# A change to a kernel

A Trainium2 kernel in raw Bass for eight cores. Each change is traced through the code before it is run; then its result is given, and at the end why.

## The inputs

The reference program's inputs, by name, type and shape, before any split over the cores:

~~~text
x: float32 [4, 128, 1024]
ctx_2048: float32 [4, 2048, 1024]
mask_BxSxS2_ff0: float32 [4, 128, 2048]
L0_xattn_Wq: float32 [1024, 1024]
L0_xattn_bq: float32 [1024]
L0_xattn_Wk: float32 [1024, 1024]
L0_xattn_bk: float32 [1024]
L0_xattn_Wv: float32 [1024, 1024]
L0_xattn_bv: float32 [1024]
L0_attn_Wq: float32 [1024, 1024]
L0_attn_Wk: float32 [1024, 1024]
L0_attn_Wv: float32 [1024, 1024]
L0_attn_Wo: float32 [1024, 1024]
L0_attn_rms_w: float32 [1024]
L0_ffn_w_gate: float32 [4096, 1024]
L0_ffn_w_up: float32 [4096, 1024]
L0_ffn_w_down: float32 [1024, 4096]
L0_ffn_ln_weight: float32 [4096]
~~~

## The kernel

This version passes the check below. Parts that the changes do not touch are left out, as marked.

~~~python
import math
from contextlib import ExitStack
import numpy as np
import concourse.bass as bass
from concourse import mybir
ALU = mybir.AluOpType
ACT = mybir.ActivationFunctionType
F32 = mybir.dt.float32
BF16 = mybir.dt.bfloat16
FP8 = mybir.dt.float8e4
I16 = mybir.dt.int16
AX = mybir.AxisListType
CORES = 8
NB = 4
P = 128
OWN = NB * P // CORES
E = 1024
EB = E // P
# ... lines 19 to 21 left out
BT = 512 // P
VT = KO // P
I = 4096
IH = I // 2
IC = IH // 512
NH = 16
HD = E // NH
# ... lines 29 to 33 left out
ULK = 3 * EB + VT
ULQ, ULV, UWO = ULK + 8, ULK + 16, ULK + 24
UNITS = ULK + 32
LOADS = [*UC[0:2], *UQ, *UC[2:4], *UK[0:4], *UC[4:8], *UK[4:8], *UC[8:12], *UV[0:4], *UC[12:], *UV[4:8], *range(ULK, UNITS)]
R, RL = 8, 4
# ... lines 39 to 48 left out
SLOT, TURN, LAST = ring_slots()
# ... lines 50 to 59 left out
ROUNDED = {"exp": 2, "keys": (4, 5, 6, 8), "merged": 12, "maximum": 15, "context": NG, "values": UP + 10,
           "decay": UP + 9, "scores": UP + 15, "norm": UP + 15, "output": DOWN,
           "hidden": DOWN + 3}
TERNARY = {"keys": (3, 4, 5, 7), "merged": 9, "maximum": 12, "context": NG, "values": UP + 8,
           "decay": UP + 8, "scores": UP + 10, "output": DOWN, "exp": 2, "hidden": DOWN + 2}
# ... lines 65 to 72 left out
def dma_order():
    before = list(zip(GATE_BEFORE + UP_BEFORE + DOWN_BEFORE, FFN_ORDER))
    order = []
    for n in range(UNITS + 1):
        order += [("f", f) for b, f in before if b == n]
        order += [("a", k) for k in LOADS[n:n + 1]]
    return order
ORDER = dma_order()
MASK_AFTER = (UC[3], UC[3], UC[7], UC[11])
def rounds_on_act(r):
# ... lines 83 to 89 stand in the diff
        def at(name, kib, shape, dt):
            return nc.alloc_sbuf_tensor_at(name, shape, dt, offset=base + int(kib * KIB))
        def f_room(f):
# ... lines 93 to 98 left out
        raw = [at(f"ffn_raw{f}", f_room(f), [P, 2048], F32) for f in range(NF)]
        w16 = [at(f"w16_{f}", f_room(f), [P, 2, 2048], I16)[:, :, 0:1024] for f in range(NF)]
        tern = [at(f"tern{f}", f_room(f - f % NG + f % NG // 4) + (2, 6, 0, 4)[f % 4], [P, 2, 1024], FP8) for f in range(DOWN)]
        tern += [at(f"tern{f}", f_room(f), [P, 2, 2048], BF16)[:, :, 0:1024] for f in range(DOWN, NF)]
        ring = [at(f"ring{s}", 128 + 4 * s, [P, 1024], F32) for s in range(R)]
        keysT = at("keysT", 188, [P, EB, 512], F32)
        x = at("x", 160, [P, E], F32)
        xT = at("xT", 164, [P, EB, P], F32)
        vnew = at("vnew", 32, [P, E], F32)
        stage = at("stage", 172, [P, E], F32)
        ktok = at("ktok", 172, [P, E], F32)
        qT = at("qT", 176, [P, EB, P], F32)
        pT = at("pT", 180, [P, BT, P], F32)
        junk = at("junk", 186, [P, 2048], FP8)
# ... lines 113 to 130 stand in the diff
        xqT = at("xqT", 184, [P, EB, OWN], BF16)
        hq16 = at("hq16", 24, [P, IH], I16)
        hqb = at("hqb", 28, [P, IH], BF16)
        hqT = at("hqT", 160, [P, IH // P, P], BF16)
        at_small = [204 * KIB]
        def small(name, shape, dt=F32):
            n = int(np.prod(shape[1:])) * (2 if dt in (BF16, I16) else 4)
            t = at(name, at_small[0] / KIB, shape, dt)
            at_small[0] += (n + 31) // 32 * 32
            return t
        ident = small("ident", [P, P])
# ... lines 142 to 155 stand in the diff
        rsum = small("rsum", [P, KB])
# ... lines 157 to 178 stand in the diff
            return ps[0:rows, b:b + 2, :].rearrange("p b c -> p (b c)")
        def sem(name):
            return es.enter_context(nc.semaphore(name))
        x_landed = sem("x_landed")
        ident_landed = sem("ident_landed")
# ... lines 184 to 186 left out
        rot_landed = sem("rot_landed")
# ... lines 188 to 190 left out
        ring_landed = [sem(f"ring_landed{s}") for s in range(R)]
        ffn_landed = [sem(f"ffn_landed{s}") for s in range(NG)]
        out_landed = sem("out_landed")
# ... lines 194 to 199 stand in the diff
        unit_used = sem("unit_used")
        tx_done = sem("tx_done")
        tq_done = sem("tq_done")
# ... lines 203 to 206 left out
        own_done = sem("own_done")
# ... lines 208 to 214 left out
        spread_done = sem("spread_done")
# ... lines 216 to 227 left out
        exp_done = sem("exp_done")
        alpha_done = sem("alpha_done")
        pT_ready = sem("pT_ready")
# ... lines 231 to 237 stand in the diff
        lqT_done = sem("lqT_done")
        v_act, v_dve = sem("v_act"), sem("v_dve")
        a_evac = sem("a_evac")
# ... lines 241 to 248 stand in the diff
        abs_act, abs_dve = sem("abs_act"), sem("abs_dve")
        tot_ready = sem("tot_ready")
        scales = sem("scales")
# ... lines 252 to 263 left out
        y_done = sem("y_done")
        def wait_unit(eng, k):
            eng.wait_ge(ring_landed[SLOT[k]], 16 * TURN[k])
# ... lines 267 to 272 left out
        def _(sp):
            sp.dma_start(x[:], x_in).then_inc(x_landed, 16)
            sp.dma_start(ident[:], ident_in).then_inc(ident_landed, 16)
            def source(k):
                for first, units in enumerate((UQ, UK, UV)):
                    if k in units:
                        return wx[EB * first + units.index(k)]
                return ctx[UC.index(k)] if k < ULK else wl[k - ULK]
            for kind, n in ORDER:
                if kind == "a":
                    if LAST[n] is not None:
                        sp.wait_ge(unit_used, LAST[n] + 1)
                    sp.dma_start(ring[SLOT[n]][:], source(n)).then_inc(ring_landed[SLOT[n]], 16)
                else:
                    m, u = divmod(n, NG)
                    if m == 1 and u < 2:
                        sp.wait_ge(scores_done, KB)
                    elif m == 1 and u < FIRST_UP + 1:
                        sp.wait_ge(pv_done, 1)
                    elif m == 1:
                        sp.wait_ge(ternary, u + 1)
                    elif m == 2 and u < OVER_UP:
                        sp.wait_ge(ternary, UP + FIRST_UP + u + 1)
                    elif m == 2 and u < OVER_UP + 2:
                        sp.wait_ge(unit_used, UNITS)
                    elif m == 2:
                        sp.wait_ge(gate_done, u - OVER_UP - 1)
                    sp.dma_start(raw[n][:], wf[n]).then_inc(ffn_landed[n % NG], 16)
                if (kind, n) == ("a", UQ[-1]):
                    sp.dma_start(bias[:], bqk).then_inc(bias_landed, 16)
                for b, mark in enumerate(MASK_AFTER):
                    if (kind, n) == ("a", mark):
                        if b >= 2:
                            sp.wait_ge(pt_done, b - 1)
                        sp.dma_start(sc[:, b % 2, :], mask[:, 512 * b:512 * b + 512]).then_inc(mask_landed[b % 2], 16)
                if (kind, n) == ("a", UV[-1]):
# ... lines 309 to 322 stand in the diff
            nc.gpsimd.memset(ones[:], 1.0).then_inc(consts_made, 1)
# ... lines 324 to 333 stand in the diff
                    pool.wait_ge(rstd_ready, n)
                nc.gpsimd.tensor_scalar(vpe[:], v, scale, eps, ALU.mult, ALU.add).then_inc(pchain, 1)
                pool.wait_ge(pchain, n + 2)
                nc.gpsimd.tensor_tensor(rstd[:, n:n + 1], vpe[:], mhalf[:], ALU.pow).then_inc(rstd_ready, 1)
        @block.scalar
        def _(act):
            done = {"abs": 0, "round": 0, "sums": 0}
# ... lines 341 to 345 left out
            def sum_abs(upto):
                for f in FFN_ORDER[done["abs"]:upto]:
                    if sums_on_act(f):
                        wait_ffn(act, f)
                        done["sums"] += 1
                        junk_free(abs_act, done["sums"])
                        nc.scalar.activation(junk[:], raw[f][:], ACT.Abs, accum_out=absacc[:, f:f + 1],
                                             saturate=False).then_inc(abs_act, 1)
                done["abs"] = max(done["abs"], upto)
            def round_weights(upto):
                for r in range(done["round"], upto):
# ... lines 357 to 360 left out
                    nc.scalar.activation(w16[r], raw[r][:].rearrange("p (h c) -> p h c", h=2), ACT.Copy, scale=wscale[:, m:m + 1]).then_inc(round_act, 1)
                done["round"] = max(done["round"], upto)
            def take_tokens(n):
                act.wait_ge(tx_done, 2 * n + 1)
                nc.scalar.copy(xT[:, 0:4, :].rearrange("p c t -> p (c t)"), ps[:, 4, :]).then_inc(xT_act, 1)
            def take_keys(t, b=4):
                cols = slice(t % BT * P, t % BT * P + P)
                act.wait_ge(keys_transposed, 2 * t + 1)
                if t < VT:
                    ins = nc.scalar.copy(keysT[:, 0:4, cols], ps[:, b, :].rearrange("p (c t) -> p c t", c=4))
                else:
                    for c in range(4):
                        ins = nc.scalar.activation(keysT[:, c, cols], ps[:, 4, c * P:(c + 1) * P], ACT.Identity,
                                                   bias=bias[:, EB + c:EB + c + 1])
# ... lines 375 to 378 left out
            act.wait_ge(unit_used, UQ[-1] + 1)
            nc.scalar.copy(stage[:, 0:512], ps[:, 2, :]).then_inc(q_act, 1)
# ... lines 381 to 387 left out
            for b in range(KB):
# ... lines 389 to 392 left out
                nc.scalar.activation(sc[:, b % 2, :], sc[:, b % 2, :], ACT.Exp, bias=negmax[:, b:b + 1],
                                     accum_out=rsum[:, b:b + 1]).then_inc(exp_done, 1)
                if b:
                    nc.scalar.activation(alpha[:, b:b + 1], kmax[:, b - 1:b], ACT.Exp, bias=negmax[:, b:b + 1]).then_inc(alpha_done, 1)
                if b == 1:
                    act.wait_ge(unit_used, UK[-1] + 1)
                    nc.scalar.copy(ktok[:, 0:512], ps[:, 0, :]).then_inc(k_act, 1)
# ... lines 400 to 406 left out
                        take_keys(BT * (b + 1) + j)
                        if b == MEAN_BLOCK:
                            round_weights(ROUNDED["keys"][j])
# ... lines 410 to 416 stand in the diff
            act.wait_ge(ltk_done, 1)
# ... lines 418 to 440 stand in the diff
            for ic in range(IC):
# ... lines 442 to 452 stand in the diff
                if ic >= 2:
                    act.wait_ge(hw_done, ic - 1)
                    act.wait_ge(hsq_done, ic - 1)
                act.wait_ge(gate_done, ic + 1)
                nc.scalar.activation(hid[:, ic % 2, :], ps[:, ic, :], ACT.Silu, scale=scg[:]).then_inc(silu_done, 1)
# ... lines 458 to 460 left out
                nc.scalar.activation(junk[:, 0:512], hid[:, ic % 2, :], ACT.Square,
                                     accum_out=hss[:, ic:ic + 1], saturate=False).then_inc(hsq_done, 1)
            round_weights(ROUNDED["hidden"])
            for m in (0, 2):
                cols = slice(512 * m, 512 * m + 512)
                act.wait_ge(hscale_done, 1)
                nc.scalar.activation(hq16[:, cols], hw[:, cols], ACT.Copy, scale=hsc[:]).then_inc(hq16_act, 1)
            act.wait_ge(thq_done, 1)
            nc.scalar.copy(hqT[:, 0:8, :].rearrange("p c t -> p (c t)"), ps[:, 3, :].bitcast(BF16)).then_inc(hqT_act, 1)
# ... lines 470 to 472 left out
        def _(dve):
            count = [0]
            done = {"abs": 0, "round": 0}
            def link(ins):
                count[0] += 1
                ins.then_inc(chain, 1)
                dve.wait_ge(chain, count[0])
            def sum_abs(upto):
                for f in FFN_ORDER[done["abs"]:upto]:
                    if not sums_on_act(f):
                        wait_ffn(dve, f)
                        nc.vector.tensor_reduce(absacc[:, f:f + 1], raw[f][:], AX.X, ALU.add,
                                                apply_absolute_value=True).then_inc(abs_dve, 1)
                done["abs"] = max(done["abs"], upto)
            def mean_sum(m):
# ... lines 488 to 491 left out
                nc.vector.tensor_reduce(tot[:, m:m + 1], absacc[:, NG * m:NG * m + NG], AX.X, ALU.add).then_inc(tot_ready, 1)
            def mean_take(m):
                dve.wait_ge(mean_done, m + 1)
                link(nc.vector.tensor_scalar(wmean[:, m:m + 1], ps[:, MEAN_BANK[m], 0:1], 1.0 / (I * E), 1e-5,
                                             ALU.mult, ALU.max))
# ... lines 497 to 503 left out
            def make_ternary(upto):
                for r in range(done["round"], upto):
                    m, n = divmod(r, NG)
                    scale = wscale[:, m:m + 1]
# ... lines 508 to 518 left out
            def layer_stats(src):
                for h in range(2):
                    ins = nc.vector.bn_stats(stats[:, h, :], src[:, 512 * h:512 * h + 512])
                link(ins)
                nc.vector.bn_aggr(mv[:], stats[:].rearrange("p h s -> p (h s)")).then_inc(var_ready, 1)
# ... lines 524 to 526 left out
            def take_tokens(n):
                dve.wait_ge(tx_done, 2 * n + 2)
                nc.vector.tensor_copy(xT[:, 4:8, :].rearrange("p c t -> p (c t)"), ps[:, 5, :]).then_inc(xT_dve, 1)
            dve.wait_ge(x_landed, 16)
            layer_stats(x)
            dve.wait_ge(ident_landed, 16)
            nc.vector.tensor_copy(identb[:], ident[:]).then_inc(consts_made, 1)
            normalise(stage[:], x[:], 0).then_inc(normed, 1)
            take_tokens(0)
            def take_keys(t, b=4):
                cols = slice(t % BT * P, t % BT * P + P)
# ... lines 538 to 547 left out
            dve.wait_ge(unit_used, UQ[-1] + 1)
            nc.vector.tensor_copy(stage[:, 512:E], ps[:, 3, :]).then_inc(q_dve, 1)
# ... lines 550 to 556 left out
            for b in range(KB):
# ... lines 558 to 564 left out
                link(nc.vector.tensor_reduce(kmax[:, b:b + 1], block_sc, AX.X, ALU.max))
                if b:
                    link(nc.vector.tensor_tensor(kmax[:, b:b + 1], kmax[:, b:b + 1], kmax[:, b - 1:b], ALU.max))
                nc.vector.tensor_scalar(negmax[:, b:b + 1], kmax[:, b:b + 1], -1.0, None, ALU.mult).then_inc(max_done, 1)
                if b == 1:
                    dve.wait_ge(unit_used, UK[-1] + 1)
                    nc.vector.tensor_copy(ktok[:, 512:E], ps[:, 1, :]).then_inc(k_dve, 1)
# ... lines 572 to 574 left out
                if b == KB - 1:
                    make_ternary(TERNARY["maximum"])
                    dve.wait_ge(bv_landed, 16)
                    dve.wait_ge(unit_used, UV[-1] + 1)
                    for h in range(2):
                        half = slice(512 * h, 512 * h + 512)
                        nc.vector.tensor_tensor(vnew[:, half], ps[:, h, :], vnew[:, half], ALU.add).then_inc(vnew_done, 1)
                dve.wait_ge(pt_done, b + 1)
                nc.vector.tensor_copy(pT[:].rearrange("p c t -> p (c t)"), ps[:, 7, :]).then_inc(pT_ready, 1)
                if b < KB - 1:
# ... lines 585 to 588 left out
                    dve.wait_ge(unit_used, UC[BT * b + BT - 1] + 1)
                    if b:
                        dve.wait_ge(alpha_done, b)
                        dve.wait_ge(merged, b)
                        nc.vector.scalar_tensor_tensor(octx[:], octx[:], alpha[:, b:b + 1], pair(2), ALU.mult, ALU.add).then_inc(merged, 1)
                    else:
                        nc.vector.tensor_copy(octx[:], pair(2)).then_inc(merged, 1)
# ... lines 596 to 599 left out
            for b in range(1, KB):
                before = rsum[:, 0:1] if b == 1 else den[:, b - 1:b]
                link(nc.vector.scalar_tensor_tensor(den[:, b:b + 1], before, alpha[:, b:b + 1], rsum[:, b:b + 1], ALU.mult, ALU.add))
            link(nc.vector.reciprocal(rinv[:, 0:1], den[:, KB - 1:KB]))
            link(nc.vector.tensor_tensor(rinv[:, 1:2], rinv[:, 0:1], alpha[:, KB - 1:KB], ALU.mult))
            dve.wait_ge(merged, KB - 1)
            link(nc.vector.scalar_tensor_tensor(x[:], octx[:], rinv[:, 1:2], x[:], ALU.mult, ALU.add))
            make_ternary(TERNARY["context"])
            dve.wait_ge(pv_done, 1)
            for h in range(2):
                cols = slice(512 * h, 512 * h + 512)
                nc.vector.scalar_tensor_tensor(x[:, cols], ps[:, 2 + h, :], rinv[:, 0:1], x[:, cols],
                                               ALU.mult, ALU.add).then_inc(x_added, 1)
            dve.wait_ge(x_added, 2)
# ... lines 614 to 643 stand in the diff
            dve.wait_ge(unit_used, UWO)
            nc.vector.tensor_copy(vtok[:, 512:E], ps[:, 1, :]).then_inc(v_dve, 1)
            make_ternary(TERNARY["decay"])
            dve.wait_ge(decay_landed, 16)
            for par in range(2):
                dve.wait_ge(a_done, par + 1)
# ... lines 650 to 679 stand in the diff
            dve.wait_ge(lnb_done, IC)
            sum_abs(SUMMED["products"])
            def hidden(ic):
                cols = slice(512 * ic, 512 * ic + 512)
                dve.wait_ge(up_done, ic + 1)
                dve.wait_ge(silu_done, ic + 1)
                nc.vector.scalar_tensor_tensor(hid[:, ic % 2, :], ps[:, 4 + ic, :], scu[:], hid[:, ic % 2, :],
                                               ALU.mult, ALU.mult).then_inc(hid_done, 1)
# ... lines 688 to 690 left out
                nc.vector.tensor_tensor(hw[:, cols], hid[:, ic % 2, :], lnb[:, cols], ALU.mult).then_inc(hw_done, 1)
                dve.wait_ge(hw_done, ic + 1)
                return nc.vector.tensor_reduce(hmax[:, ic:ic + 1], hw[:, cols], AX.X, ALU.max, apply_absolute_value=True)
# ... lines 694 to 698 left out
            link(ins)
            nc.vector.tensor_reduce(hst[:, 1:2], hmax[:], AX.X, ALU.max)
            dve.wait_ge(hsq_done, IC)
            nc.vector.tensor_reduce(hst[:, 0:1], hss[:], AX.X, ALU.add).then_inc(hst_ready, 1)
            dve.wait_ge(swap_done, 1)
            dve.wait_ge(hst_ready, 1)
            nc.vector.tensor_tensor(hsum[:], hst[:, 0:1], ps[:, 1, 0:1], ALU.add).then_inc(var_ready, 1)
            link(nc.vector.tensor_tensor(amax[:, 1:2], hst[:, 1:2], ps[:, 1, 1:2], ALU.max))
            round_ahead(ROUNDED_ON_DVE[2][0])
            dve.wait_ge(rstd_ready, 5)
            link(nc.vector.tensor_scalar(amax[:, 1:2], amax[:, 1:2], rstd[:, 4:5], 1e-5, ALU.mult, ALU.max))
            link(nc.vector.reciprocal(s127[:, 1:2], amax[:, 1:2]))
            nc.vector.scalar_tensor_tensor(hsc[:], s127[:, 1:2], 127.0, rstd[:, 4:5], ALU.mult, ALU.mult).then_inc(hscale_done, 1)
            dve.wait_ge(hscale_done, 1)
            for m in (1, 3):
                cols = slice(512 * m, 512 * m + 512)
                nc.vector.tensor_scalar(hq16[:, cols], hw[:, cols], hsc[:], 127.0, ALU.mult, ALU.min).then_inc(hq16_dve, 1)
            for m in range(4):
                cols = slice(512 * m, 512 * m + 512)
# ... lines 718 to 721 left out
                nc.vector.tensor_scalar(hqb[:, cols], hq16[:, cols], -128.0, 127.0, ALU.max, ALU.min).then_inc(hq_done, 1)
            make_ternary(TERNARY["hidden"])
            dve.wait_ge(thq_done, 2)
# ... lines 725 to 733 stand in the diff
                pe.wait_ge(normed, n + 1)
                for c in range(EB):
                    ins = nc.tensor.transpose(ps[:, 4 + c // 4, (c % 4) * P:(c % 4 + 1) * P],
                                              stage[:, c * P:(c + 1) * P], ident[:])
# ... lines 738 to 741 left out
            def project(units, b, chunks, lhs):
                for c in chunks:
                    wait_unit(pe, units[c])
                    for h in range(2):
# ... lines 746 to 751 stand in the diff
                    if c % 4 == 3:
                        ins.then_inc(done, 1)
            def transpose_keys(t, b=4):
# ... lines 755 to 762 left out
                transpose_features(ring[SLOT[UC[t]]] if t < VT else ktok, b, keys_transposed)
            def scores(b):
                pe.wait_ge(keysT_act, BT * (b + 1))
                pe.wait_ge(keysT_dve, BT * (b + 1))
                for c in range(EB):
                    ins = nc.tensor.matmul(ps[:, 6, :], qT[:, c, :], keysT[:, c, :], start=(c == 0), stop=(c == EB - 1))
                ins.then_inc(scores_done, 1)
            def block_values(b):
                pe.wait_ge(exp_done, b + 1)
                for c in range(BT):
                    ins = nc.tensor.transpose(ps[:, 7, c * P:(c + 1) * P], sc[:, b % 2, c * P:(c + 1) * P], ident[:])
                ins.then_inc(pt_done, 1)
                for c in range(BT):
# ... lines 776 to 784 left out
                    values = ring[SLOT[UC[t]]] if t < VT else vnew
# ... lines 786 to 788 left out
                    if t < VT:
                        ins.then_inc(unit_used, 1)
# ... lines 791 to 795 left out
            pe.wait_ge(ident_landed, 16)
# ... lines 797 to 799 left out
            project(UQ, 2, range(EB), xT)
# ... lines 801 to 809 left out
            for b, (units, chunks) in enumerate(((UK, range(0, 4)), (UK, range(4, 8)), (UV, range(0, 4)), (UV, range(4, 8)))):
# ... lines 811 to 813 left out
                if units is UV and chunks[0] == 0:
                    pe.wait_ge(k_act, 1)
                    pe.wait_ge(k_dve, 1)
                project(units, 0, chunks, xT)
                if b == MEAN_BLOCK:
                    pe.wait_ge(scales, 1)
# ... lines 820 to 841 stand in the diff
            pe.wait_ge(lqT_done, 1)
            pe.wait_ge(scales, 2)
            for par in range(2):
                rows = slice(HD * par, HD * par + HD)
                for hp in range(NH // 2):
                    ins = nc.tensor.matmul(ps[:, (5, 2)[par], hp * OWN:(hp + 1) * OWN], lkT[rows, hp, :], lqT[rows, hp, :],
                                           start=True, stop=True)
                ins.then_inc(a_done, 1)
# ... lines 850 to 880 stand in the diff
                for c in range(EB):
                    f = first + 4 * ic + c // 2
                    pe.wait_ge(ternary, f + 1)
                    for t in range(2):
                        ins = nc.tensor.matmul(ps[OWN * t:OWN * t + OWN, b + ic, :], xqT[:, c, :],
                                               tern[f][:, c % 2, 512 * t:512 * t + 512], start=(c == 0), stop=(c == EB - 1))
                ins.then_inc(done, 1)
            pe.wait_ge(lnb_done, IC)
            for ic in range(IC):
# ... lines 890 to 896 stand in the diff
                pe.wait_ge(hq_done, 2 * m + 2)
                for c in range(8):
                    j = 8 * m + c
                    ins = nc.tensor.transpose(ps[:, 3 + m, :].bitcast(BF16)[:, c * P:(c + 1) * P], hqb[:, j * P:(j + 1) * P], identb[:])
# ... lines 901 to 903 left out
            for ib in range(I // P):
# ... lines 905 to 907 left out
                for h in range(2):
                    ins = nc.tensor.matmul(ps[OWN * h:OWN * h + OWN, 2, :], hqT[:, j, OWN * t:OWN * t + OWN], tern[f][:, ib % 2, 512 * h:512 * h + 512],
                                           start=(ib == 0), stop=(ib == I // P - 1))
            ins.then_inc(down_done, 1)
def _constants(half):
    own = np.arange(OWN * half, OWN * half + OWN)
    order = np.concatenate([own, np.arange(OWN * (1 - half), OWN * (1 - half) + OWN)])
    freq = (1.0 / 1024.0) ** np.linspace(0.0, 1.0, HD // 4, dtype=np.float32)
    freq = np.concatenate([freq.astype(np.float32), np.zeros(HD // 4, np.float32)])
    theta = order.astype(np.float32)[:, None] * freq[None, :]
# ... lines 918 to 923 stand in the diff
    diff = own[None, :] - order[:, None]
# ... lines 925 to 931 stand in the diff
        for ic in range(IC):
            rows[t, ic, ic, t] = 1.0
    return rows.reshape(2 * IC, IC * P)
def kernel(**inputs):
    import concourse.bacc as _bacc
    from concourse.bass_utils import run_bass_kernel_spmd as _run
    a = {k: np.asarray(v) for k, v in inputs.items()}
    ctx = a["ctx_2048"]
    def rows(w_io):
        return w_io.reshape(EB, P, E)
    def hidden_units(w):
        return w.reshape(2, IC, 512, EB // 2, 2, P).transpose(1, 3, 5, 4, 0, 2).reshape(NG, P, 2048)
    down = a["L0_ffn_w_down"].T.reshape(NG, 2, P, E).transpose(0, 2, 1, 3).reshape(NG, P, 2048)
    shared = {
        "wx": np.concatenate([rows(a[f"L0_xattn_W{n}"].T) for n in "qkv"]),
        "bqk": np.concatenate([a[f"L0_xattn_b{n}"].reshape(EB, P) for n in "qk"]).T,
        "bv": a["L0_xattn_bv"],
        "wl": np.concatenate([rows(a[f"L0_attn_W{n}"]) for n in "kqvo"]),
        "wf": np.concatenate([hidden_units(a["L0_ffn_w_gate"]), hidden_units(a["L0_ffn_w_up"]), down]),
        "lnw_in": np.stack([a["L0_ffn_ln_weight"].reshape(2 * IC, 512), _spread()], axis=1),
        "rmsw": a["L0_attn_rms_w"].reshape(EB, P).T,
        "ident_in": np.eye(P, dtype=np.float32),
# ... lines 954 to 973 stand in the diff
        maps.append({k: one[k] if k in one else shared[k] for k in names})
    nc = _bacc.Bacc("TRN2", target_bir_lowering=False, num_devices=CORES)
    args = [nc.dram_tensor(k, maps[0][k].shape, F32, kind="ExternalInput").ap() for k in names]
    out = nc.dram_tensor("out", (OWN, E), F32, kind="ExternalOutput").ap()
    build(nc, *args, out)
    r = _run(nc, maps, core_ids=list(range(CORES)))
    return np.stack([np.concatenate([r.results[2 * b]["out"], r.results[2 * b + 1]["out"]]) for b in range(NB)])
~~~

## The check

Each version is built for the chip and then run in the instruction-level simulator with its race detector on. The run must end, and the outputs must be finite and agree with the reference within bounds. A version can fail by a data race, a semaphore race, a deadlock, NaN or inf, wrong values, a read of memory that it has not written, or a refusal by the build. The simulator fills memory that was never written with NaN and refuses most reads of bytes that still belong to an earlier tile.

## Change 1, to the kernel above

~~~diff
--- before.py
+++ after.py
@@ -83,7 +83,7 @@
     return r % NG not in ROUNDED_ON_DVE[r // NG]
 def sums_on_act(f):
     return f % NG not in SUMMED_ON_DVE[f // NG]
-def build(nc, x_in, mask, ctx, wx, bqk, bv, wl, wf, lnw_in, rmsw, rot_cos, rot_sin, decay, ident_in, swap_in, out):
+def build(nc, x_in, mask, ctx, wx, bqk, bv, wl, wf, lnw_in, rmsw, rot_in, decay, ident_in, swap_in, out):
     es = ExitStack()
     with es:
         base = (nc.sbuf_base + 31) // 32 * 32
@@ -113,18 +113,18 @@
         octx = at("octx", 168, [P, E], F32)
         sc = at("sc", 182, [P, 2, 512], F32)
         rot1 = at("rot1", 180, [P, E], F32)
-        otok = at("otok", 164, [P, E], F32)
+        otok = at("otok", 164, [P, E // 2], F32)
         asb = at("asb", 160, [P, 2, 512], F32)
-        xd = at("xd", 168, [P, E], F32)
+        xd = at("xd", 168, [P, E // 2], F32)
         rot2 = at("rot2", 172, [P, E], F32)
-        oT = at("oT", 172, [P, EB, P], F32)
+        oT = at("oT", 172, [P, EB, OWN], F32)
         lkT = at("lkT", 176, [P, EB, P], F32)
         vtok = at("vtok", 180, [P, E], F32)
         lqT = at("lqT", 184, [P, EB, OWN], F32)
-        xn3 = at("xn3", 160, [P, E], F32)
+        xn3 = at("xn3", 160, [P, E // 2], F32)
         hw = at("hw", 160, [P, IH], F32)
-        xq16 = at("xq16", 172, [P, E], I16)
-        xqb = at("xqb", 174, [P, E], BF16)
+        xq16 = at("xq16", 172, [P, E // 2], I16)
+        xqb = at("xqb", 174, [P, E // 2], BF16)
         hid = at("hid", 172, [P, 2, 512], F32)
         lnw = at("lnw", 164, [2 * IC, 2, 512], F32)
         lnb = at("lnb", 176, [P, IH], F32)
@@ -142,14 +142,11 @@
         swap = small("swap", [P, P])
         identb = small("identb", [P, P], BF16)
         ones = small("ones", [P, P])
-        cosT = small("cosT", [P, HD])
-        sinT = small("sinT", [P, HD])
+        rot = small("rot", [P, 4, HD])
         bias = small("bias", [P, 2 * EB])
         wrms = small("wrms", [P, EB])
-        mhalf = small("mhalf", [P, 1])
         stats = small("stats", [P, 2, 6])
         mv = small("mv", [P, 2])
-        vpe = small("vpe", [P, 1])
         rstd = small("rstd", [P, 5])
         kmax = small("kmax", [P, KB])
         negmax = small("negmax", [P, KB])
@@ -157,22 +154,17 @@
         alpha = small("alpha", [P, KB])
         den = small("den", [P, KB])
         rinv = small("rinv", [P, 2])
-        ssq = small("ssq", [P, 1])
         absacc = small("absacc", [P, NF])
         tot = small("tot", [P, 3])
         wmean = small("wmean", [P, 3])
         wscale = small("wscale", [P, 3])
         amax = small("amax", [P, 2])
         s127 = small("s127", [P, 2])
-        isx = small("isx", [P, 1])
-        scg = small("scg", [P, 1])
-        scu = small("scu", [P, 1])
         hss = small("hss", [P, IC])
         hmax = small("hmax", [P, IC])
         hst = small("hst", [P, 2])
-        hsum = small("hsum", [P, 1])
-        hsc = small("hsc", [P, 1])
-        yscale = small("yscale", [P, 1])
+        scalars = small("scalars", [P, 10])
+        mhalf, vpe, ssq, ssum, isx, scg, scu, hsum, hsc, yscale = (scalars[:, n:n + 1] for n in range(10))
         assert base + at_small[0] <= nc.sbuf_usable_end, (base + at_small[0], nc.sbuf_usable_end)
         ps = es.enter_context(nc.psum_tensor("ps", [P, 8, 512], F32))
         def pair(b, rows=P):
@@ -194,6 +186,10 @@
         consts_made = sem("consts_made")
         var_ready = sem("var_ready")
         ssq_ready = sem("ssq_ready")
+        ssum_ready = sem("ssum_ready")
+        xstats_ready = sem("xstats_ready")
+        xmax_ready = sem("xmax_ready")
+        xswap_done = sem("xswap_done")
         rstd_ready = sem("rstd_ready")
         chain = sem("chain")
         pchain = sem("pchain")
@@ -231,7 +227,7 @@
         merged = sem("merged")
         vnew_done = sem("vnew_done")
         x_added = sem("x_added")
-        xd_act, xd_dve = sem("xd_act"), sem("xd_dve")
+        xd_act = sem("xd_act")
         krot_done = sem("krot_done")
         qrot_done = sem("qrot_done")
         lkT_act, lkT_dve = sem("lkT_act"), sem("lkT_dve")
@@ -241,8 +237,6 @@
         o_act, o_dve = sem("o_act"), sem("o_dve")
         oT_act, oT_dve = sem("oT_act"), sem("oT_dve")
         xscale_done = sem("xscale_done")
-        xd_kept = sem("xd_kept")
-        xq16_done = sem("xq16_done")
         xq_done = sem("xq_done")
         xqT_done = sem("xqT_done")
         lnb_done = sem("lnb_done")
@@ -309,14 +303,13 @@
                     sp.wait_ge(ternary, FIRST_UP + 1)
                     sp.dma_start(vnew[:], bv.partition_broadcast(P)).then_inc(bv_landed, 16)
                 if (kind, n) == ("a", UC[8]):
-                    sp.dma_start(cosT[:], rot_cos).then_inc(rot_landed, 16)
-                    sp.dma_start(sinT[:], rot_sin).then_inc(rot_landed, 16)
+                    sp.dma_start(rot[:].rearrange("p k d -> p (k d)"), rot_in).then_inc(rot_landed, 16)
                     sp.dma_start(swap[:], swap_in).then_inc(ident_landed, 16)
                     sp.dma_start(wrms[:], rmsw).then_inc(wrms_landed, 16)
             sp.wait_ge(y_done, 1)
             for h in range(2):
                 sp.dma_start(out[:, 512 * h:512 * h + 512],
-                             xd[OWN * h:OWN * h + OWN, 0:512]).then_inc(out_landed, 16)
+                             xd[OWN * h:OWN * h + OWN, :]).then_inc(out_landed, 16)
             sp.wait_ge(out_landed, 32)
         @block.gpsimd
         def _(pool):
@@ -324,10 +317,10 @@
             nc.gpsimd.memset(mhalf[:], -0.5).then_inc(pchain, 1)
             pool.wait_ge(pchain, 1)
             for n, (v, scale, eps) in enumerate([(mv[:, 1:2], 1.0, 1e-5), (mv[:, 1:2], 1.0, 1e-5),
-                                                 (ssq[:], 1.0 / E, 1e-5), (mv[:, 1:2], 1.0, 1e-5),
+                                                 (ssum[:], 1.0 / E, 1e-5), (mv[:, 1:2], 1.0, 1e-5),
                                                  (hsum[:], 1.0 / I, 1e-6)]):
                 if n == 2:
-                    pool.wait_ge(ssq_ready, 1)
+                    pool.wait_ge(ssum_ready, 1)
                 else:
                     pool.wait_ge(var_ready, n + 1 if n < 2 else n)
                 if n:
@@ -410,7 +403,7 @@
             round_weights(ROUNDED["context"])
             take_tokens(1)
             act.wait_ge(own_done, 1)
-            nc.scalar.copy(xd[:, 0:512], ps[:, 6, :]).then_inc(xd_act, 1)
+            nc.scalar.copy(xd[:], ps[:, 6, :]).then_inc(xd_act, 1)
             round_weights(NG)
             act.dma_start(asb[:], decay).then_inc(decay_landed, 16)
             sum_abs(DOWN)
@@ -418,23 +411,27 @@
             nc.scalar.copy(lkT[:, 0:4, :].rearrange("p c t -> p (c t)"), ps[:, 6, :]).then_inc(lkT_act, 1)
             round_weights(ROUNDED["values"])
             act.wait_ge(ltq_done, 1)
-            nc.scalar.copy(lqT[:].rearrange("p c t -> p (c t)"), ps[:, 4, :]).then_inc(lqT_done, 1)
+            nc.scalar.copy(lqT[:].rearrange("p (h j) t -> p j h t", h=2), ps[:, 4, :].rearrange("p (j h t) -> p j h t", j=4, h=2)).then_inc(lqT_done, 1)
             act.wait_ge(unit_used, UWO)
             nc.scalar.copy(vtok[:, 0:512], ps[:, 0, :]).then_inc(v_act, 1)
             round_weights(ROUNDED["scores"])
             act.wait_ge(o_done, 1)
-            nc.scalar.copy(otok[:, 0:512], ps[:, 6, :]).then_inc(o_act, 1)
+            nc.scalar.copy(otok[:, 0:256], ps[:, 6, 0:256]).then_inc(o_act, 1)
             junk_free(ssq_ready, 1)
+            act.wait_ge(o_act, 1)
             act.wait_ge(o_dve, 1)
-            nc.scalar.activation(junk[:, 0:E], pair(6), ACT.Square, accum_out=ssq[:],
+            nc.scalar.activation(junk[:, 0:512], otok[:], ACT.Square, accum_out=ssq[:],
                                  saturate=False).then_inc(ssq_ready, 1)
             round_weights(ROUNDED["norm"])
             act.wait_ge(to_done, 1)
             act.wait_ge(wrms_landed, 16)
-            for c in range(4):
-                ins = nc.scalar.activation(oT[:, c, :], ps[:, 4, c * P:(c + 1) * P], ACT.Copy, scale=wrms[:, c:c + 1])
+            for j in range(2):
+                for h in range(2):
+                    c = 4 * h + j
+                    ins = nc.scalar.activation(oT[:, c, :], ps[:, 4, j * P + h * OWN:j * P + h * OWN + OWN], ACT.Copy, scale=wrms[:, c:c + 1])
             ins.then_inc(oT_act, 1)
             act.wait_ge(to_done, 2)
+            act.wait_ge(ssq_ready, 1)
             act.dma_start(lnw[:], lnw_in).then_inc(lnw_landed, 16)
             round_weights(ROUNDED["output"])
             sum_abs(SUMMED["output"])
@@ -442,11 +439,9 @@
                 act.wait_ge(spread_done, ic + 1)
                 nc.scalar.copy(lnb[:, 512 * ic:512 * ic + 512], ps[:, 4 + ic, :]).then_inc(lnb_done, 1)
             sum_abs(SUMMED["residual"])
-            act.wait_ge(xscale_done, 1)
-            nc.scalar.activation(xq16[:, 0:512], xn3[:, 0:512], ACT.Copy, scale=s127[:, 0:1]).then_inc(xq16_done, 1)
             act.wait_ge(txq_done, 1)
-            nc.scalar.copy(xqT[:].rearrange("p c t -> p (c t)"), ps[:, 2, 0:256].bitcast(BF16)).then_inc(xqT_done, 1)
-            nc.scalar.copy(xd[OWN:P, 0:512], xd[OWN:P, 512:E]).then_inc(xd_kept, 1)
+            nc.scalar.copy(xqT[:].rearrange("p (h j) t -> p j h t", h=2),
+                           ps[:, 2, 0:256].bitcast(BF16).rearrange("p (j h t) -> p j h t", j=4, h=2)).then_inc(xqT_done, 1)
             sum_abs(SUMMED["tokens"])
             act.wait_ge(scg_ready, 1)
             for ic in range(IC):
@@ -614,30 +609,27 @@
             layer_stats(x)
             normalise(stage[:], x[:], 1).then_inc(normed, 1)
             take_tokens(1)
-            dve.wait_ge(own_done, 1)
-            nc.vector.tensor_copy(xd[:, 512:E], ps[:, 7, :]).then_inc(xd_dve, 1)
-            def rotate(dst, b, rows):
-                heads = "p (h d) -> p h d"
+            def rotate(dst, src, k, heads):
+                cols = slice(0, heads * HD)
+                whole = "p (h d) -> p h d"
                 halves = "p (h s d) -> p h s d"
-                table = [rows, NH, HD]
-                src = pair(b, rows)
-                nc.vector.tensor_tensor(rot1[0:rows].rearrange(heads, h=NH), src.rearrange(heads, h=NH),
-                                        cosT[0:rows].unsqueeze(1).broadcast_to(table), ALU.mult)
+                nc.vector.tensor_tensor(rot1[:, cols].rearrange(whole, h=heads), src.rearrange(whole, h=heads),
+                                        rot[:, k, :].unsqueeze(1).broadcast_to([P, heads, HD]), ALU.mult)
                 for s in range(2):
                     d = slice(32 * s, 32 * s + 32)
-                    ins = nc.vector.tensor_tensor(dst[0:rows].rearrange(halves, h=NH, s=2)[:, :, s, :],
-                                                  src.rearrange(halves, h=NH, s=2)[:, :, 1 - s, :],
-                                                  sinT[0:rows, d].unsqueeze(1).broadcast_to([rows, NH, 32]), ALU.mult)
+                    ins = nc.vector.tensor_tensor(dst[:, cols].rearrange(halves, h=heads, s=2)[:, :, s, :],
+                                                  src.rearrange(halves, h=heads, s=2)[:, :, 1 - s, :],
+                                                  rot[:, k + 1, d].unsqueeze(1).broadcast_to([P, heads, 32]), ALU.mult)
                 link(ins)
-                return nc.vector.tensor_tensor(dst[0:rows], dst[0:rows], rot1[0:rows], ALU.add)
+                return nc.vector.tensor_tensor(dst[:, cols], dst[:, cols], rot1[:, cols], ALU.add)
             make_ternary(NG)
-            dve.wait_ge(rot_landed, 32)
+            dve.wait_ge(rot_landed, 16)
             dve.wait_ge(unit_used, ULQ)
-            rotate(rot2, 0, P).then_inc(krot_done, 1)
+            rotate(rot2, pair(0), 0, NH).then_inc(krot_done, 1)
             dve.wait_ge(ltk_done, 2)
             nc.vector.tensor_copy(lkT[:, 4:8, :].rearrange("p c t -> p (c t)"), ps[:, 7, :]).then_inc(lkT_dve, 1)
             dve.wait_ge(unit_used, ULV)
-            rotate(rot2, 2, OWN).then_inc(qrot_done, 1)
+            rotate(rot2, ps[:, 2, :], 2, NH // 2).then_inc(qrot_done, 1)
             mean_sum(1)
             mean_take(1)
             make_ternary(TERNARY["values"])
@@ -650,30 +642,41 @@
                 nc.vector.tensor_tensor(asb[:, par, :], ps[:, (5, 2)[par], :], asb[:, par, :], ALU.mult).then_inc(a_evac, 1)
             make_ternary(TERNARY["scores"])
             dve.wait_ge(o_done, 1)
-            nc.vector.tensor_copy(otok[:, 512:E], ps[:, 7, :]).then_inc(o_dve, 1)
+            nc.vector.tensor_copy(otok[:, 256:512], ps[:, 7, 0:256]).then_inc(o_dve, 1)
             dve.wait_ge(to_done, 2)
             dve.wait_ge(wrms_landed, 16)
-            for c in range(4, EB):
-                ins = nc.vector.tensor_scalar(oT[:, c, :], ps[:, 3, (c - 4) * P:(c - 3) * P], wrms[:, c:c + 1], None, ALU.mult)
+            for j in range(2, 4):
+                for h in range(2):
+                    c = 4 * h + j
+                    ins = nc.vector.tensor_scalar(oT[:, c, :], ps[:, 3, (j - 2) * P + h * OWN:(j - 2) * P + h * OWN + OWN],
+                                                  wrms[:, c:c + 1], None, ALU.mult)
             ins.then_inc(oT_dve, 1)
+            dve.wait_ge(ssq_ready, 1)
+            dve.wait_ge(xswap_done, 1)
+            nc.vector.tensor_tensor(ssum[:], ssq[:], ps[:, 7, 0:1], ALU.add).then_inc(ssum_ready, 1)
             make_ternary(TERNARY["output"])
             sum_abs(SUMMED["output"])
             dve.wait_ge(unit_used, UNITS)
             dve.wait_ge(rstd_ready, 3)
-            link(nc.vector.scalar_tensor_tensor(xd[:], pair(0), rstd[:, 2:3], xd[:], ALU.mult, ALU.add))
-            layer_stats(xd)
+            dve.wait_ge(xd_act, 1)
+            link(nc.vector.scalar_tensor_tensor(xd[:], ps[:, 0, :], rstd[:, 2:3], xd[:], ALU.mult, ALU.add))
+            nc.vector.bn_stats(stats[:, 0, :], xd[:]).then_inc(xstats_ready, 1)
+            dve.wait_ge(xswap_done, 2)
+            link(nc.vector.tensor_copy(stats[:, 1, :], ps[:, 7, 0:6]))
+            nc.vector.bn_aggr(mv[:], stats[:].rearrange("p h s -> p (h s)")).then_inc(var_ready, 1)
             dve.wait_ge(var_ready, 3)
             link(nc.vector.tensor_scalar(xn3[:], xd[:], mv[:, 0:1], None, ALU.subtract))
-            link(nc.vector.tensor_reduce(amax[:, 0:1], xn3[:], AX.X, ALU.max, apply_absolute_value=True))
+            nc.vector.tensor_reduce(amax[:, 0:1], xn3[:], AX.X, ALU.max, apply_absolute_value=True).then_inc(xmax_ready, 1)
+            dve.wait_ge(xmax_ready, 1)
+            dve.wait_ge(xswap_done, 3)
+            link(nc.vector.tensor_tensor(amax[:, 0:1], amax[:, 0:1], ps[:, 7, 0:1], ALU.max))
             dve.wait_ge(rstd_ready, 4)
             link(nc.vector.tensor_scalar(amax[:, 0:1], amax[:, 0:1], rstd[:, 3:4], 1e-5, ALU.mult, ALU.max))
             link(nc.vector.reciprocal(s127[:, 0:1], amax[:, 0:1]))
             nc.vector.scalar_tensor_tensor(s127[:, 0:1], s127[:, 0:1], 127.0, rstd[:, 3:4], ALU.mult, ALU.mult).then_inc(xscale_done, 1)
             dve.wait_ge(xscale_done, 1)
-            link(nc.vector.tensor_scalar(xq16[:, 512:E], xn3[:, 512:E], s127[:, 0:1], 127.0, ALU.mult, ALU.min))
-            nc.vector.tensor_scalar(xqb[:, 512:E], xq16[:, 512:E], -128.0, 127.0, ALU.max, ALU.min).then_inc(xq_done, 1)
-            dve.wait_ge(xq16_done, 1)
-            nc.vector.tensor_scalar(xqb[:, 0:512], xq16[:, 0:512], -128.0, 127.0, ALU.max, ALU.min).then_inc(xq_done, 1)
+            link(nc.vector.tensor_scalar(xq16[:], xn3[:], s127[:, 0:1], 127.0, ALU.mult, ALU.min))
+            nc.vector.tensor_scalar(xqb[:], xq16[:], -128.0, 127.0, ALU.max, ALU.min).then_inc(xq_done, 1)
             link(nc.vector.tensor_scalar(isx[:], amax[:, 0:1], 1.0 / 127.0, None, ALU.mult))
             nc.vector.tensor_scalar(scg[:], isx[:], wmean[:, 0:1], None, ALU.mult).then_inc(scg_ready, 1)
             link(nc.vector.tensor_scalar(scu[:], isx[:], wmean[:, 1:2], None, ALU.mult))
@@ -725,9 +728,8 @@
             nc.vector.tensor_copy(hqT[:, 8:16, :].rearrange("p c t -> p (c t)"), ps[:, 4, :].bitcast(BF16)).then_inc(hqT_dve, 1)
             link(nc.vector.tensor_scalar(yscale[:], amax[:, 1:2], 1.0 / 127.0, wmean[:, 2:3], ALU.mult, ALU.mult))
             make_ternary(NF)
-            dve.wait_ge(xd_kept, 1)
             dve.wait_ge(down_done, 1)
-            nc.vector.scalar_tensor_tensor(xd[:, 0:512], ps[:, 2, :], yscale[:], xd[:, 0:512], ALU.mult, ALU.add).then_inc(y_done, 1)
+            nc.vector.scalar_tensor_tensor(xd[:], ps[:, 2, :], yscale[:], xd[:], ALU.mult, ALU.add).then_inc(y_done, 1)
         @block.tensor
         def _(pe):
             def transpose_tokens(n):
@@ -746,6 +748,16 @@
                         ins = nc.tensor.matmul(ps[:, b + h, :], lhs[:, c, :], ring[SLOT[units[c]]][:, 512 * h:512 * h + 512],
                                                start=(c == 0), stop=(c == EB - 1))
                     ins.then_inc(unit_used, 1)
+            def project_halves(units, b, chunks, lhs):
+                for c in chunks:
+                    wait_unit(pe, units[c])
+                    for h in range(2):
+                        ins = nc.tensor.matmul(ps[OWN * h:OWN * h + OWN, b, :], lhs[:, c, 0:OWN],
+                                               ring[SLOT[units[c]]][:, 512 * h:512 * h + 512],
+                                               start=(c == 0), stop=(c == EB - 1))
+                    ins.then_inc(unit_used, 1)
+            def across(src, n, done):
+                nc.tensor.matmul(ps[:, 7, 0:n], swap[:], src, start=True, stop=True).then_inc(done, 1)
             def transpose_features(src, b, done):
                 for c in range(EB):
                     ins = nc.tensor.transpose(ps[:, b + c // 4, (c % 4) * P:(c % 4 + 1) * P], src[:, c * P:(c + 1) * P], ident[:])
@@ -820,22 +832,20 @@
                 block_values(b)
             transpose_tokens(1)
             for h in range(2):
-                for t in range(2):
-                    ins = nc.tensor.matmul(ps[OWN * t:OWN * t + OWN, 6 + h, :], ident[:, 0:OWN], x[:, 512 * h:512 * h + 512],
-                                           start=True, stop=True)
+                ins = nc.tensor.matmul(ps[OWN * h:OWN * h + OWN, 6, :], ident[:, 0:OWN], x[:, 512 * h:512 * h + 512],
+                                       start=True, stop=True)
             ins.then_inc(own_done, 1)
             project(range(ULK, ULK + EB), 0, range(EB), xT)
-            project(range(ULQ, ULQ + EB), 2, range(EB), xT)
+            project_halves(range(ULQ, ULQ + EB), 2, range(EB), xT)
             pe.wait_ge(krot_done, 1)
             pe.wait_ge(xd_act, 1)
-            pe.wait_ge(xd_dve, 1)
             transpose_features(rot2, 6, ltk_done)
             project(range(ULV, ULV + EB), 0, range(MEAN_CHUNK), xT)
             mean_weight(1)
             project(range(ULV, ULV + EB), 0, range(MEAN_CHUNK, EB), xT)
             pe.wait_ge(qrot_done, 1)
-            for c in range(EB):
-                ins = nc.tensor.transpose(ps[:, 4, c * OWN:(c + 1) * OWN], rot2[0:OWN, c * P:(c + 1) * P], ident[0:OWN, 0:OWN])
+            for j in range(4):
+                ins = nc.tensor.transpose(ps[:, 4, j * P:(j + 1) * P], rot2[:, j * P:(j + 1) * P], ident[:])
             ins.then_inc(ltq_done, 1)
             pe.wait_ge(lkT_act, 1)
             pe.wait_ge(lkT_dve, 1)
@@ -850,31 +860,37 @@
             pe.wait_ge(a_evac, 2)
             pe.wait_ge(v_act, 1)
             pe.wait_ge(v_dve, 1)
-            for h in range(NH):
+            for g in range(NH // 2):
                 for t in range(2):
-                    ins = nc.tensor.matmul(ps[OWN * t:OWN * t + OWN, 6 + h // 8, (h % 8) * HD:(h % 8 + 1) * HD],
+                    h = g + t * (NH // 2)
+                    ins = nc.tensor.matmul(ps[OWN * t:OWN * t + OWN, 6 + g // 4, (g % 4) * HD:(g % 4 + 1) * HD],
                                            asb[:, h % 2, (h // 2) * OWN:(h // 2 + 1) * OWN], vtok[:, h * HD:(h + 1) * HD],
                                            start=True, stop=True)
             ins.then_inc(o_done, 1)
             pe.wait_ge(o_act, 1)
             pe.wait_ge(o_dve, 1)
-            for c in range(EB):
-                o = (c % 4) * P
-                ins = nc.tensor.transpose(ps[:, 4 - c // 4, o:o + P], otok[:, c * P:(c + 1) * P], ident[:])
-                if c % 4 == 3:
+            for j in range(4):
+                ins = nc.tensor.transpose(ps[:, 4 - j // 2, (j % 2) * P:(j % 2 + 1) * P], otok[:, j * P:(j + 1) * P], ident[:])
+                if j % 2 == 1:
                     ins.then_inc(to_done, 1)
+            pe.wait_ge(ident_landed, 32)
+            pe.wait_ge(ssq_ready, 1)
+            across(ssq[:], 1, xswap_done)
             pe.wait_ge(oT_act, 1)
             pe.wait_ge(oT_dve, 1)
-            project(range(UWO, UWO + EB), 0, range(EB), oT)
+            project_halves(range(UWO, UWO + EB), 0, range(EB), oT)
+            pe.wait_ge(xstats_ready, 1)
+            across(stats[:, 0, :], 6, xswap_done)
             pe.wait_ge(lnw_landed, 16)
             for ic in range(IC):
                 nc.tensor.matmul(ps[:, 4 + ic, :], lnw[:, 1, ic * P:(ic + 1) * P], lnw[:, 0, :],
                                  start=True, stop=True).then_inc(spread_done, 1)
+            pe.wait_ge(xmax_ready, 1)
+            across(amax[:, 0:1], 1, xswap_done)
             pe.wait_ge(consts_made, 2)
-            pe.wait_ge(xq_done, 2)
-            for c in range(EB):
-                ins = nc.tensor.transpose(ps[:, 2, :].bitcast(BF16)[:, c * OWN:(c + 1) * OWN], xqb[0:OWN, c * P:(c + 1) * P],
-                                          identb[0:OWN, 0:OWN])
+            pe.wait_ge(xq_done, 1)
+            for j in range(4):
+                ins = nc.tensor.transpose(ps[:, 2, :].bitcast(BF16)[:, j * P:(j + 1) * P], xqb[:, j * P:(j + 1) * P], identb[:])
             ins.then_inc(txq_done, 1)
             pe.wait_ge(xqT_done, 1)
             def hidden_products(first, b, ic, done):
@@ -890,7 +906,6 @@
                 hidden_products(GATE, 0, ic, gate_done)
                 hidden_products(UP, 4, ic, up_done)
             mean_weight(2)
-            pe.wait_ge(ident_landed, 32)
             pe.wait_ge(hst_ready, 1)
             nc.tensor.matmul(ps[:, 1, 0:2], swap[:], hst[:], start=True, stop=True).then_inc(swap_done, 1)
             for m in range(2):
@@ -918,6 +933,8 @@
     cos, sin = np.cos(theta), np.sin(theta)
     rot_cos = np.concatenate([cos, cos], axis=1).astype(np.float32)
     rot_sin = np.concatenate([sin, -sin], axis=1).astype(np.float32)
+    twice = np.concatenate([np.arange(OWN), np.arange(OWN)])
+    rot = np.concatenate([rot_cos, rot_sin, rot_cos[twice], rot_sin[twice]], axis=1)
     start = 2.0 ** (-2.0 ** (-(math.log2(NH) - 3)))
     slopes = np.array([start * start ** i for i in range(NH)], np.float32)
     r = np.exp(-slopes)
@@ -925,7 +942,7 @@
     decay = np.zeros((P, 2, NH // 2, OWN), np.float32)
     for h in range(NH):
         decay[:, h % 2, h // 2, :] = np.where(diff >= 0, r[h] ** np.maximum(diff, 0).astype(np.float32), 0.0)
-    return order, rot_cos, rot_sin, decay.reshape(P, 2, 512)
+    return order, rot, decay.reshape(P, 2, 512)
 def _spread():
     rows = np.zeros((2, IC, IC, 2, OWN), np.float32)
     for t in range(2):
@@ -954,20 +971,19 @@
         "swap_in": np.roll(np.eye(P, dtype=np.float32), P // 2, axis=1),
     }
     shared = {k: np.ascontiguousarray(v, dtype=np.float32) for k, v in shared.items()}
-    names = ["x_in", "mask", "ctx", "wx", "bqk", "bv", "wl", "wf", "lnw_in", "rmsw", "rot_cos", "rot_sin", "decay",
+    names = ["x_in", "mask", "ctx", "wx", "bqk", "bv", "wl", "wf", "lnw_in", "rmsw", "rot_in", "decay",
              "ident_in", "swap_in"]
     maps = []
     for core in range(CORES):
         b, half = divmod(core, 2)
-        order, rot_cos, rot_sin, decay = _constants(half)
+        order, rot, decay = _constants(half)
         old = ctx[b, :KO, :]
         mask = a["mask_BxSxS2_ff0"][b][order]
         one = {
             "x_in": a["x"][b][order],
             "mask": np.concatenate([mask[:, :KO], mask[:, KO:][:, order]], axis=1),
             "ctx": old.reshape(VT, P, E),
-            "rot_cos": rot_cos,
-            "rot_sin": rot_sin,
+            "rot_in": rot,
             "decay": decay,
         }
         one = {k: np.ascontiguousarray(v, dtype=np.float32) for k, v in one.items()}
~~~

### Trace

1. The hunks in the diff's order.
   - `build` takes `rot_in`. `otok`, `xd`, `xn3`, `xq16` and `xqb` halve to 512 columns, and `oT` becomes `[P, EB, OWN]`.
   - `rot [P,4,HD]` replaces `cosT`/`sinT`. Nine one-column tiles plus the new `ssum` become columns of `scalars`.
   - Semaphores `ssum_ready`, `xstats_ready`, `xmax_ready` and `xswap_done` are added; `xd_dve`, `xd_kept` and `xq16_done` go.
   - SP: one rot DMA, and output from the whole of `xd`. Pool: reads `ssum` for n=2.
   - ACT: `xd`, `lqT`, `otok`, Square, `oT` and `xqT` are re-indexed; a wait precedes the `lnw` DMA.
   - DVE: `rotate`, `otok`, `oT`, `ssum`, residual, stats, absolute maximum, quantisation, final add.
   - PE: `project_halves`, `across` (bank 7), own tokens in bank 6, q transposes, attention output, `across` three times, xq transposes, and an earlier `ident_landed` wait.
   - Host: `rot` concatenated from four tables.

2. Small space. In 32-byte steps: ident 512, swap 512, identb 256, ones 512, rot 1024, bias 64, wrms 32, stats 64, mv 32, rstd 32. With `KB` = 4 (the four entries of `MASK_AFTER`) the five per-block tiles take 160. `rinv` takes 32, `absacc` 192 for 48 columns, the three means 96, `amax` and `s127` 64, `hss`, `hmax` and `hst` 96, `scalars` 64. The total is 3744 bytes above 204 KiB, 288 more than before. A 4 KiB tail holds it, if the end is at the 208 KiB that the Trainium skill's SBUF page gives as usable.

3. Rotary tables. One DMA increments `rot_landed` by 16 and DVE waits for 16. The host array is 4 × 64 = 256 columns, as the tile is. For q, `rot[:, 2, :]` repeats the first 64 rows in both halves, which matches token t at rows t and 64+t. `src` is bank 2, eight heads of 64 columns. Shapes agree.

4. Does `project_halves` destroy its own accumulation? For c=0 both h=0 (partitions 0–63) and h=1 (64–127) have `start` in one bank. The Trainium skill's PSUM page says the clear covers the bank in the quadrants written only, so quadrants 0–1 and 2–3 stay separate. c=1..7 accumulate in each. That closes.

5. Layout of q. The transpose of `rot2[:, j*P:(j+1)*P]` puts column h·64+t into bank 4 at j·128+h·64+t, carrying feature 512h+128j+p. `lqT` reads `(j h t)` into chunk 4h+j: j=0,h=1 gives chunk 4, features 512 to 639; j=3,h=1 gives chunk 7. Right. `xqT` and `oT` use the same map. The attention output places head g+8t at rows 64t, bank 6+g//4: g=0 goes to column 0 of bank 6, g=7 to columns 192:256 of bank 7. The copies take 0:256 of each bank.

6. Lifetimes in SBUF. `otok` occupies 164–166 KiB and `lnw` 164–168. Is `otok` still being read when the `lnw` DMA lands? PE's reads end at `to_done` 2, and ACT's own Square is covered by `act.wait_ge(ssq_ready, 1)`; both precede the DMA. `oT` (172–174) meets `xq16` (172–173): DVE writes the latter after `unit_used` reaches `UNITS`, which follows the last product from `oT`. `xd` (168–170) is written after `own_done`, past the last read of `octx`. These close.

7. The first exchange. `across(ssq[:], 1, xswap_done)` writes bank 7 column 0 after `o_dve`, so `otok`'s read of bank 7 is past. `swap` is covered by `pe.wait_ge(ident_landed, 32)`. DVE waits `xswap_done` 1, adds, and raises `ssum_ready`. Pool waits for that, and `rstd_ready` 3 leads to the residual and `xstats_ready`. The second `across` follows `xstats_ready`, so the first result was read before it is replaced.

8. The second exchange. PE:
   `across(stats[:, 0, :], 6, xswap_done)`
   `pe.wait_ge(lnw_landed, 16)`
   `nc.tensor.matmul(ps[:, 4 + ic, :], lnw[:, 1, ...], lnw[:, 0, :], start=True, stop=True)`
   DVE: `dve.wait_ge(xswap_done, 2)`, then `tensor_copy(stats[:, 1, :], ps[:, 7, 0:6])`.
   Which banks does the spread loop write? `I` = 4096, `IH` = 2048, `IC` = 4, so ic=0,1,2,3 write banks 4, 5, 6 and 7. The last trip overwrites all 512 columns of bank 7, the six exchanged statistics among them.
   Is that trip held until DVE's copy? `lnw_landed` depends on ACT's DMA, issued after `to_done` 2 and `ssq_ready` 1, well upstream of the copy. The loop has no other wait. `xswap_done` 2 lets DVE start; no DVE increment comes back to PE. So DVE's read of `ps[:, 7, 0:6]` and PE's write of bank 7 have no order between them. The PSUM page also makes same bank and quadrant by two engines at once a collision.

9. Could the wait at the third exchange close it? `pe.wait_ge(xmax_ready, 1)` follows the DVE copy, but stands after the spread loop on PE's queue. It orders the third `across` after the copy, not spread ic=3.

10. The third exchange has its own gap. ACT reads `ps[:, 7, :]` into `lnb` for ic=3 after `spread_done` 4. PE then runs `across(amax[:, 0:1], 1, xswap_done)`, writing bank 7 column 0, having waited only on `xmax_ready`. The wait `pe.wait_ge(lnb_done, IC)` comes later, before `mean_weight(2)`'s neighbourhood. ACT's read and this write are unordered too, and DVE's read of column 0 can share the bank with ACT's copy.

11. Remaining counts. `var_ready` gets 1 and 2 from `layer_stats`, 3 from `bn_aggr`, 4 from `hsum`, as Pool expects. `xq_done` is raised once and awaited at 1. `xswap_done` runs 1, 2, 3. `xd_act` is awaited before the residual and before transposes into bank 6. No cycle: each exchange waits on earlier DVE, ACT or DMA work only.

12. Layouts, space and counts hold. The missing edges around bank 7 hold on any schedule: spread ic=3 against the statistics read, then the third exchange against the `lnb` read. The first is met first; if timing lets it bite, the statistics would also be wrong, but with a race detector running the unordered pair itself is the expected report. The forecast is a data race on PSUM bank 7.

Verdict before the run: it fails with a data race (chance of passing: 4 in 100).

### Result

The version failed with a data race.

~~~text
PsumBankConflict: PSUM bank conflict (core 0): DVE READ(ps) and the earlier PE WRITE(ps) both use PSUM bank 7, partitions 0-31, and nothing orders them: the earlier instruction is PE instruction #402 and engine DVE is only synchronized with PE instructions through #398.
Prior Instruction I-1839 :  PE Matmult out=[dt.float32@ps_set+3584:[[4096, 128], [1, 512]]] in=[dt.float32@lnw_226_set:[[1024, 8], [1, 512]], dt.float32@lnw_226_set+896:[[1024, 8], [1, 128]]] start_tensor_calc=True stop_tensor_calc=True tile_size=(32, 128) tile_position=(0, 0)  update:S[spread_done]++1
Current Instruction I-1139 : DVE TensorCopy wait:S[xswap_done]>=2 out=[dt.float32@stats_239_set+6:[[12, 128], [1, 6]]] in=[dt.float32@ps_set+3584:[[4096, 128], [1, 6]]]  update:S[chain]++1
~~~

## Trying a fix

Step 8 found it: PE #402, I-1839, is the spread product for ic=3 into bank 7; DVE I-1139 reads the six statistics there, ordered only through PE #398. The exchanges need a bank the spread leaves alone; bank 1 also cures step 10.

~~~diff
--- before.py
+++ after.py
@@ -654,5 +654,5 @@
             dve.wait_ge(ssq_ready, 1)
             dve.wait_ge(xswap_done, 1)
-            nc.vector.tensor_tensor(ssum[:], ssq[:], ps[:, 7, 0:1], ALU.add).then_inc(ssum_ready, 1)
+            nc.vector.tensor_tensor(ssum[:], ssq[:], ps[:, 1, 0:1], ALU.add).then_inc(ssum_ready, 1)
             make_ternary(TERNARY["output"])
             sum_abs(SUMMED["output"])
@@ -663,5 +663,5 @@
             nc.vector.bn_stats(stats[:, 0, :], xd[:]).then_inc(xstats_ready, 1)
             dve.wait_ge(xswap_done, 2)
-            link(nc.vector.tensor_copy(stats[:, 1, :], ps[:, 7, 0:6]))
+            link(nc.vector.tensor_copy(stats[:, 1, :], ps[:, 1, 0:6]))
             nc.vector.bn_aggr(mv[:], stats[:].rearrange("p h s -> p (h s)")).then_inc(var_ready, 1)
             dve.wait_ge(var_ready, 3)
@@ -670,5 +670,5 @@
             dve.wait_ge(xmax_ready, 1)
             dve.wait_ge(xswap_done, 3)
-            link(nc.vector.tensor_tensor(amax[:, 0:1], amax[:, 0:1], ps[:, 7, 0:1], ALU.max))
+            link(nc.vector.tensor_tensor(amax[:, 0:1], amax[:, 0:1], ps[:, 1, 0:1], ALU.max))
             dve.wait_ge(rstd_ready, 4)
             link(nc.vector.tensor_scalar(amax[:, 0:1], amax[:, 0:1], rstd[:, 3:4], 1e-5, ALU.mult, ALU.max))
@@ -758,5 +758,5 @@
                     ins.then_inc(unit_used, 1)
             def across(src, n, done):
-                nc.tensor.matmul(ps[:, 7, 0:n], swap[:], src, start=True, stop=True).then_inc(done, 1)
+                nc.tensor.matmul(ps[:, 1, 0:n], swap[:], src, start=True, stop=True).then_inc(done, 1)
             def transpose_features(src, b, done):
                 for c in range(EB):
~~~

Bank 1 is last read for vtok, before v_dve, which PE awaits. The output projection uses bank 0 only. Each exchange follows the DVE read of the previous one, and gate product ic=1 follows xq_done, past the third read. No count or space total changes, and no wait is added that could form a cycle. What remains is a second fault hidden behind the first, in the layouts or in a left-out wait. Chance of passing: 88 in 100.

The patched version passed the check.

The run confirms that the bank 7 report is gone and that the check finds no fault in the patched version; the patched version was not run on a chip. The try's "need a bank the spread leaves alone" is too strict: a wait that held spread ic=3 until DVE's read was done would also have ordered the reported pair. The patch cures the fault: no wait is added, and no overlap or part of the change is given up. The first exchange was already ordered, and moves with the shared `across` line. No run tested the third exchange's move alone, so its need rests on step 10's reading.

## Why change 1 failed

The deciding rule is in the message and in the Trainium skill's PSUM page, which guards by bank and quadrant, whatever the columns. Before the change no exchange stood ahead of the spread loop. The last readers of bank 7 ahead of that loop were DVE's `otok` copy and ACT's Square over `pair(6)`, and PE's waits on `o_dve` and `oT_act` put both before the spread.

A chip would be exposed too: overlap raises `PSUM_COLLISION`, and a later read takes spread values as statistics. No chip run is shown.

The trace in hindsight. Step 8 decided it, and step 9 rightly kept `xmax_ready` from closing it.

Step 10 holds; "before `mean_weight(2)`'s neighbourhood" is only loose about `pe.wait_ge(lnb_done, IC)`, which stands before the loop of `hidden_products`, with `mean_weight(2)` after it. Its third-exchange race was not reported on its own; the patched version lacks it, as that exchange now writes bank 1.

Step 2's `KB` = 4 was inferred from `MASK_AFTER`, its definition being left out, and its "3744 bytes" rests on that and on `NF` = 48.

To carry over. When a small result is parked in a PSUM bank, run the producer's following loop to its last bank index, and look for an order from the reader to the write, by a wait of the writing engine on the reader or through other engines; the reader's wait on the producer orders only one direction.
